# A change to a kernel

A Trainium2 kernel in raw Bass. Each change is traced through the code before it is run; then its result is given, and at the end why.

## The inputs

From the reference program:

~~~python
kernel_name = 'mk_gnn_resnorm_d4_gnn_r16_f676d5'
~~~

The reference program's inputs, by name, type and shape:

~~~text
x: float32 [6250, 16]
src: int32 [200000]
dst: int32 [200000]
edge_attr_16: float32 [200000, 16]
edge_weight: float32 [200000]
edge_weight1: float32 [200000, 1]
L1_gnn_W_msg: float32 [16, 256]
L1_gnn_b_msg: float32 [256]
L1_gnn_W_attn: float32 [16, 256]
L1_gnn_b_attn: float32 [256]
L2_gnn_W: float32 [16, 16]
L2_gnn_b: float32 [16]
L3_gnn_eps1: float32 []
L3_gnn_w1a: float32 [16, 16]
L3_gnn_b1a: float32 [16]
L3_gnn_w1b: float32 [16, 16]
L3_gnn_b1b: float32 [16]
L3_gnn_eps2: float32 []
L3_gnn_w2a: float32 [16, 16]
L3_gnn_b2a: float32 [16]
L3_gnn_w2b: float32 [16, 16]
L3_gnn_b2b: float32 [16]
~~~

## The kernel

This version passes the check below. Parts that the changes do not touch are left out, as marked.

~~~python
import concourse.bass as bass
from concourse import mybir
from contextlib import ExitStack
P = 128
N, E, D = 6250, 200000, 16
U = 28
R = 16
# ... lines 8 to 14 stand in the diff
NG = K // U
AG = K // G
SL = (NB + 1) // 2
NS = 2 * SL
DD = D * D
TW = 2 * DD
# ... lines 21 to 25 left out
DC = 7
Q = 7
QW = Q * D
DW = DC * D
NCH = NB // DC
PB = 4
F = D + 1
FROM = (0, 6, 10)
# ... lines 34 to 41 stand in the diff
BF = mybir.dt.bfloat16
HF = mybir.dt.float16
I32 = mybir.dt.int32
ALU = mybir.AluOpType
ACT = mybir.ActivationFunctionType
AX = mybir.AxisListType
def gnn_program(nc, x, src_in, dst_in, ew_in, ew1_in, ef_in, att_w, ident, dense_w, biases, eps, out):
    es = ExitStack()
    def sb(name, shape, dt=FP):
        return es.enter_context(nc.sbuf_tensor(name, shape, dt))
    def sem(name):
        return es.enter_context(nc.semaphore(name))
    def ring(name):
        return [sem(f"{name}_{i}") for i in range(2)]
    def dram(name, shape):
        return nc.dram_tensor(name, shape, FP).ap()
    with es:
        feat = [x] + [dram(f"feat{i}", (NN, D)) for i in range(1, 5)]
        run_tab = [dram(f"run_tab{i}", (P * K, D)) for i in range(4)]
        state_tab = [dram(f"state_tab{t}", (P * K, DD)) for t in range(2)]
        top_tab = dram("top_tab", (P * AG, DD))
        quot_tab = nc.dram_tensor("quot_tab", (K, P), HF).ap()
        src = nc.dram_tensor("src_sorted", (P, K), I32).ap()
        dst = nc.dram_tensor("dst_sorted", (P + 2, K), I32).ap()
        ew, ew1, ef = dram("ew_sorted", (P, K)), dram("ew1_sorted", (P, K)), dram("ef_sorted", (P, K * F))
        place_tab = dram("place_tab", (NN, 1))
        idm = sb("idm", [P, P])
# ... lines 69 to 85 left out
        fidx = sb("fidx", [P, 3], I32)
        frow = sb("frow", [P, P])
        rows = sb("rows", [P, 4, P])
        flag = sb("flag", [P, 1], I32)
        place = sb("place", [P, NB])
        below = sb("below", [P, NB])
        lower = sb("lower", [P, P])
        loweri = sb("loweri", [P, P], I32)
        key = sb("key", [P, 2], I32)
        rec = sb("rec", [P, 2 + F])
        got_place = sb("got_place", [P, 1])
        tcol = sb("tcol", [P, 6])
        spot = sb("spot", [P, 3], I32)
        sidx = sb("sidx", [P, K], I32)
        cidx = sb("cidx", [P, 2, A], I32)
# ... lines 101 to 104 left out
        pring = sb("pring", [P, 2], I32)
        parts = sb("parts", [P, NB, 3, D], BF)
        amask = sb("amask", [P, R, Q])
        tailT = sb("tailT", [D, P])
        carryT = sb("carryT", [D, P])
        lead = sb("lead", [P, D])
        lead2 = sb("lead2", [P, D])
# ... lines 112 to 143 stand in the diff
        quotf = flat[:, 0:K]
        quot_src = flat[:, K:2 * K]
        compared = flat[:, 0:NS * P].rearrange("p (b q) -> p b q", b=NS)
# ... lines 147 to 153 stand in the diff
        got = sb("got", [P, NB, D])
        nt = sb("nt", [P, NB, D])
        nu = sb("nu", [P, NB, D])
        tT = nt[:].rearrange("p b c -> p (b c)")[:, 0:6 * P].rearrange("p (t q) -> p t q", q=P)
        cT = nu[:].rearrange("p b c -> p (b c)")[:, 0:6 * P].rearrange("p (t q) -> p t q", q=P)
        bd = sb("bd", [P, 5, DW])
        bias = sb("bias", [P, 5, D])
        epsb = sb("epsb", [P, 2])
        st1 = sb("st1", [P, NB])
        st2 = sb("st2", [P, NB])
# ... lines 164 to 169 stand in the diff
        s_zero = sem("s_zero")
        s_copy = sem("s_copy")
        s_part = sem("s_part")
        s_total = sem("s_total")
        s_flag = sem("s_flag")
# ... lines 175 to 194 left out
        s_loop = sem("s_loop")
# ... lines 196 to 218 left out
        s_acted = sem("s_acted")
        s_ln = sem("s_ln")
# ... lines 221 to 224 left out
        narrow = {k: ring(f"n_{k}") for k in NARROW}
        a_idx = ring("a_idx")
        a_ef = ring("a_ef")
        a_got = ring("a_got")
        a_z = ring("a_z")
# ... lines 230 to 240 stand in the diff
        AHALF = AG // 2
        block = es.enter_context(nc.Block())
        @block.sync
        def _(sp):
            def narrow_pass(n):
                q, done = narrow, n * HALF
                table = run_tab[n].rearrange("(p k) c -> p (k c)", p=P)
                def load_quot(g, s):
                    sp.dma_start(quot[:, s, :], quot_tab.rearrange("k q -> (k q)")[bass.ds((g * U + A) * P, R * P)]
                                 .partition_broadcast(P)).then_inc(q["quot"][s], 16)
                def round_(j, more_first, more_second):
                    for s in range(2):
                        sp.wait_ge(q["run"][s], done + j + 1)
# ... lines 254 to 256 left out
                        if (more_first, more_second)[s]:
                            sp.wait_ge(q["hot"][1 - s], done + j + 1 + s)
                            sp.sem_inc(s_sp, 1)
                            load_quot(2 * j + 3 + s, 1 - s)
                if n < 2:
                    sp.dma_start(wts, (ew, ew1)[n]).then_inc(s_wts, 16)
# ... lines 263 to 267 left out
                sp.wait_ge(q["hot"][0], done + 1)
                load_quot(2, 0)
                with sp.Fori(0, HALF - 2) as j:
# ... lines 271 to 277 left out
            def attention_moves(features):
                states = [table.rearrange("(p k) c -> p k c", p=P) for table in state_tab]
                tops = top_tab.rearrange("(p g) c -> p (g c)", p=P)
                def load(g, s):
                    sp.dma_start(aidx[:, s, :], src[:, bass.ds(g * G, G)]).then_inc(a_idx[s], 16)
                    sp.dma_start(efs[:, s, :], features[:, bass.ds(g * (G * F), G * F)]).then_inc(a_ef[s], 16)
                def load_after(j, s):
                    sp.wait_ge(a_z[s], j)
# ... lines 286 to 298 stand in the diff
                    for s in range(2):
                        if more:
                            load_after(j + 2, s)
                        put_states(j, s)
# ... lines 303 to 308 left out
                with sp.Fori(0, AHALF - 2) as j:
                    round_(j, True)
                round_(AHALF - 2, False)
                put_states(AHALF - 1, 0)
                put_top(AHALF - 1, 1)
                put_states(AHALF - 1, 1)
            def sort():
                with sp.Fori(1, P + 1) as r:
# ... lines 317 to 321 left out
                with sp.Fori(0, K) as k:
                    with nc.allow_non_contiguous_dma(reason="one edge of each slice"):
                        for dest, source in ((key[:, 0:1], dst_in[1:P + 1, bass.ds(k, 1)]), (key[:, 1:2], src_in[:, bass.ds(k, 1)]),
                                             (rec[:, 0:1], ew_in[:, bass.ds(k, 1)]), (rec[:, 1:2], ew1_in[:, bass.ds(k, 1)]),
                                             (rec[:, 2:2 + F], ef_in[:, bass.ds(k * F, F)])):
                            sp.dma_start(dest, source).then_inc(q_raw, 16)
# ... lines 328 to 332 left out
            for dest, source in ((src, src_in), (ew, ew_in), (dst, dst_in), (ew1, ew1_in)):
                sp.dma_start(dest, source).then_inc(s_copy, 16)
# ... lines 335 to 358 left out
        def _(pool):
# ... lines 360 to 365 left out
            def narrow_pass(n, table):
                q, done = narrow, n * HALF
                used = q["mul"] if n < 2 else q["run"]
                def round_(j, first, slice_):
                    for s in range(2):
                        pool.wait_ge(q["idx"][s], done + j + 1)
                        if not first:
                            pool.wait_ge(used[s], done + j)
                        pool.sem_inc(s_pool, 1)
                        for u in range(A):
                            blocks = u * RB // A
                            if blocks:
                                pool.wait_ge(q["pick"][s], (done + j) * RB + blocks)
                                pool.sem_inc(s_pool, 1)
                            gather(msg[:, s, u, :], table, cidx[:, s, u:u + 1]).then_inc(q["got"][s], 16)
                        if slice_:
                            pool.wait_ge(s_pidx[s], j + 1)
                            pool.sem_inc(s_pool, 1)
                            gather(slices[:, s, :], dst, pring[:, s:s + 1]).then_inc(s_slice[s], 16)
# ... lines 385 to 395 left out
                for s in range(2):
                    pool.wait_ge(q["put"][s], 16 * (done + HALF))
# ... lines 398 to 404 left out
            def attention():
                def fetch(j, s, first):
                    pool.wait_ge(a_idx[s], 16 * (j + 1))
                    if not first:
                        pool.wait_ge(a_z[s], j)
# ... lines 410 to 417 left out
                for s in range(2):
                    pool.wait_ge(a_put[s], 32 * AHALF)
                pool.wait_ge(a_top, 16 * AG)
                pool.wait_ge(s_tail, 2)
                for t in range(2):
                    gather(st[:, 0, 0, t * DD:(t + 1) * DD], state_tab[t], fidx[:, 0:1]).then_inc(s_fixed, 16)
                gather(smax[:, 0, :], top_tab, fidx[:, 1:2]).then_inc(s_fixed, 16)
                pool.wait_ge(s_lead, 2)
                for t in range(2):
                    scatter(state_tab[t], fidx[:, 0:1], st[:, 0, 1, t * DD:(t + 1) * DD]).then_inc(s_fixed, 16)
                pool.wait_ge(s_fixed, 16 * 7)
                for c in range(NCH):
                    if c >= len(nodes):
                        pool.wait_ge(s_attu, c - len(nodes) + 1)
                        pool.sem_inc(s_pool, 1)
                    for b in range(DC):
                        for t in range(2):
                            gather(nodes[c % len(nodes)][:, b, t, :], state_tab[t],
                                   endi[:, c * DC + b:c * DC + b + 1]).then_inc(s_att[c], 16)
            def one(table):
                return table.rearrange("p (k c) -> (p k) c", c=1)
            def sort():
                pool.iota(loweri[:], [[1, P]], base=0, channel_multiplier=-1).then_inc(q_place, 1)
                pool.wait_ge(q_placed, 16)
                with pool.Fori(0, K) as k:
# ... lines 443 to 451 left out
                    scatter(ef.rearrange("p (k c) -> (p k) c", c=F), spot[:, 0:1], rec[:, 2:2 + F]).then_inc(q_put[2], 16)
# ... lines 453 to 458 left out
            pool.memset(wsb[:], 0.0).then_inc(s_zero, 1)
            pool.memset(ones[:], 1.0).then_inc(s_zero, 1)
            pool.iota(nidi[:, 0:NS], [[1, NS]], base=-1, channel_multiplier=NB).then_inc(s_iota, 1)
# ... lines 462 to 478 left out
        def _(act):
            acted = [0]
            def asked(dest, source, func):
                acted[0] += 1
                act.wait_ge(s_asked, acted[0])
                nc.scalar.activation(dest, source, func).then_inc(s_acted, 1)
            def dense(i):
                act.wait_ge(s_dtr, i + 1)
                nc.scalar.activation(vT[0:DW, 0:PB, :], ps[0:DW, 0, 0:PB * P].rearrange("p (c q) -> p c q", q=P), ACT.Copy)
                nc.scalar.activation(vT[0:DW, PB:NCH, :], ps[0:DW, 1, 0:(NCH - PB) * P].rearrange("p (c q) -> p c q", q=P),
                                     ACT.Copy).then_inc(s_dcp, 1)
# ... lines 490 to 495 left out
            act.dma_start(idm[:], ident).then_inc(s_const, 16)
# ... lines 497 to 509 left out
            act.dma_start(quot_tab.rearrange("(c r) q -> r c q", r=DW), quotT[0:DW]).then_inc(s_quots, 16)
# ... lines 511 to 514 left out
            for i in range(D):
                c = sum(i >= start for start in NEW[1:3])
                act.dma_start(wsb[(i - FROM[c]) * F:(i - FROM[c] + 1) * F, c, (i - NEW[c]) * 2 * D:(i - NEW[c] + 1) * 2 * D],
                              att_w[:, i * 2 * D:(i + 1) * 2 * D]).then_inc(s_w, 16)
            q = narrow
            def next_indices(g, s):
                nc.scalar.activation(cidx[:, s, :], sidx[:, bass.ds(g * U, A)], ACT.Copy).then_inc(q["idx"][s], 1)
# ... lines 522 to 525 left out
            def index_pass(n):
                for s in range(2):
                    next_indices(s, s)
                with act.Fori(0, HALF - 1) as j:
# ... lines 530 to 537 left out
            act.wait_ge(s_sidx, 16)
            for s in range(2):
                next_indices(s, s)
            with act.Fori(0, HALF - 1) as j:
# ... lines 542 to 587 stand in the diff
            asked(st3[:], st2[:], ACT.Sqrt)
            for n in (2, 3):
                index_pass(n)
                dense(2 * n - 3)
                dense(2 * n - 2)
            asked(nu[:], nt[:], ACT.Exp)
            asked(st2[:], st1[:], ACT.Ln)
            asked(st3[:], st2[:], ACT.Sqrt)
        @block.tensor
        def _(pe):
            def carry(i, tails):
                pe.wait_ge(s_tail, 1 + i)
                for c, tail in enumerate(tails):
                    w = tail.shape[1]
                    last = nc.tensor.transpose(ps[0:w, c // PB, (c % PB) * P:(c % PB + 1) * P], tail, idm[:])
                last.then_inc(s_turn, 1)
                pe.wait_ge(s_car, 1 + i)
                for c, tail in enumerate(tails):
                    w = tail.shape[1]
                    source = cT[:, c, :] if w == P else carryT[:]
                    last = nc.tensor.transpose(ps[:, 2 + c // PB, (c % PB) * P:(c % PB) * P + w], source, idm[0:w, 0:w])
                last.then_inc(s_back, 1)
            def dense(i, w, v):
                pe.wait_ge(s_din, i + 1)
                for c in range(NCH):
                    last = nc.tensor.transpose(ps[0:DW, c // PB, (c % PB) * P:(c % PB + 1) * P],
                                               v[:, c * DC:(c + 1) * DC, :].rearrange("p b c -> p (b c)"), idm[:])
                last.then_inc(s_dtr, 1)
                pe.wait_ge(s_dcp, i + 1)
                for c in range(NCH):
                    last = nc.tensor.matmul(ps[:, 2 + c // PB, (c % PB) * DW:(c % PB + 1) * DW], vT[0:DW, c, :], bd[0:DW, w, :],
                                            start=True, stop=True)
                last.then_inc(s_dmm, 1)
            def narrow_pass(n):
                q, done = narrow, n * HALF
                pe.wait_ge(s_parts, n + 1)
                def fetch(j, s, first):
                    pe.wait_ge(q["hot"][s], done + j + 1)
                    if not first:
                        pe.wait_ge(q["read"][s], done + j)
                    for t in range(R):
                        for m in range(Q):
                            for part in range(3):
                                last = nc.tensor.matmul(
# ... lines 632 to 634 left out
                        if t % TB == TB - 1:
                            last.then_inc(q["pick"][s], 1)
# ... lines 637 to 639 left out
                with pe.Fori(1 if n == 0 else 0, HALF) as j:
# ... lines 641 to 645 left out
            nc.tensor.matmul(ps[:, 5, 0:1], ones[:], fcol[:, 4:5], start=True, stop=True).then_inc(s_total, 1)
            pe.wait_ge(s_flag, 1)
            unsorted = pe.value_load(flag[0:1, 0:1], min_val=0, max_val=P * K)
            with pe.If(unsorted > 0):
                with pe.Fori(0, K) as k:
                    pe.wait_ge(q_diag, k + 1)
                    nc.tensor.matmul(ps[:, 5, 0:P], ones[:], diag[:, 0, :], start=True, stop=True).then_inc(q_all, 1)
            pe.end_ifs()
            pe.wait_ge(s_quot, 1)
            for c in range(K // DW):
                last = nc.tensor.transpose(ps[0:DW, c // PB, (c % PB) * P:(c % PB + 1) * P], quotf[:, c * DW:(c + 1) * DW], idm[:])
            last.then_inc(s_quot, 1)
            pe.wait_ge(s_diag, 1)
            nc.tensor.matmul(ps[:, 4, 0:3 * P], ones[:], diag[:].rearrange("p a q -> p (a q)"), start=True, stop=True).then_inc(s_rows, 1)
            tail = [run[:, 1, U - 1, :]]
# ... lines 661 to 693 stand in the diff
            dense(0, 0, nt)
            narrow_pass(2)
            carry(3, tail)
            dense(1, 1, nt)
# ... lines 698 to 703 left out
        def _(dve):
# ... lines 705 to 718 left out
            def wide(ap):
                return ap.unsqueeze(2).to_broadcast([P, ap.shape[1], D])
            def everywhere(row):
                return row.unsqueeze(1).to_broadcast([P, NB, D])
            def tt(dest, a, b, op):
                return v.tensor_tensor(dest, a, b, op)
            asks = [0]
            def ask(ins):
                asks[0] += 1
                ins.then_inc(s_asked, 1)
                dve.wait_ge(s_acted, asks[0])
# ... lines 730 to 740 left out
            def sort():
# ... lines 742 to 763 left out
                with dve.Fori(0, K) as k:
                    q_start()
                    dve.wait_ge(q_load, k + 1)
                    node, rank, equals, new, last = (tcol[:, c:c + 1] for c in range(5))
                    after(v.tensor_copy(node, key[:, 0:1]))
                    v.tensor_scalar(diag[:, 0, :], idm[:], node, None, ALU.mult).then_inc(q_diag, 1)
# ... lines 770 to 780 left out
                    tt(spot[:, 2:3], last, node, ALU.add).then_inc(q_spot, 1)
# ... lines 782 to 792 left out
            v.tensor_copy(flag[:], ps[:, 5, 0:1]).then_inc(s_flag, 1)
# ... lines 794 to 812 left out
            for b in range(4):
                chunks = min(PB, K // DW - b * PB)
                last = v.tensor_copy(quotT[0:DW, b * PB:b * PB + chunks, :],
                                     ps[0:DW, b, 0:chunks * P].rearrange("p (c q) -> p c q", q=P))
            last.then_inc(s_quot, 1)
            first = dstf[:, 1:2]
# ... lines 819 to 823 left out
            v.tensor_scalar(diag[:, 2, :], idm[:], fcol[:, 1:2], None, ALU.mult).then_inc(s_diag, 1)
# ... lines 825 to 846 left out
            def narrow_pass(n):
                q, done = narrow, n * HALF
                most = n == 1
                mask = neg if most else keep
                def one_hots(j, s, first):
                    dve.wait_ge(q["quot"][s], 16 * (done + j + 1))
                    if not first:
                        dve.wait_ge(q["pick"][s], (done + j) * RB)
                    for m in range(Q):
                        last = v.tensor_scalar(hot[s][:, m, :], quot[:, s, :], count[:, 0, m:m + 1], None, ALU.is_equal)
                    last.then_inc(q["hot"][s], 1)
                def pick(j, s):
                    hold(tt(amask[:], rem[:, bass.ds((2 * j + s) * U + A, R)].unsqueeze(2).to_broadcast([P, R, Q]),
                            count[:, 1, :].unsqueeze(1).to_broadcast([P, R, Q]), ALU.is_equal))
                    dve.wait_ge(q["pick"][s], (done + j + 1) * RB)
                    tt(picked, slot[s][:, 0:R, 0:QW].rearrange("p r (q c) -> p r q c", c=D),
                       amask[:].unsqueeze(3).to_broadcast([P, R, Q, D]), ALU.mult).then_inc(q["read"][s], 1)
                    dve.wait_ge(q["read"][s], done + j + 1)
                    hold(v.tensor_reduce(msg[:, s, A:U, :], picked.rearrange("p r q c -> p r c q"), AX.X, ALU.add))
                def round_(j, more, first, slice_=False, next_=False):
                    loop_start()
                    for s in range(2):
# ... lines 869 to 873 left out
                        dve.wait_ge(q["got"][s], (done + j + 1) * (16 * A))
                        values = msg
                        if n < 2:
# ... lines 877 to 879 left out
                            dve.wait_ge(q["act"][s] if n == 0 else q["mul"][s], done + j + 1)
                        if not first:
                            dve.wait_ge(q["put"][s], 16 * (done + j))
                        for c in range(D):
                            last = v.tensor_tensor_scan(run[:, s, :, c], mring[:, s, :], values[:, s, :, c], run[:, 1 - s, U - 1, c:c + 1],
                                                        ALU.add if most else ALU.mult, ALU.max if most else ALU.add)
                        last.then_inc(q["run"][s], 1)
                        dve.wait_ge(q["run"][s], done + j + 1)
# ... lines 888 to 923 left out
                tt(lead2[:], lead[:], ps[:, 2, 0:D], ALU.max if most else ALU.add).then_inc(s_lead, 1)
                dve.wait_ge(s_node[n], 16 * NB)
            def layer_norm(dest, source):
                link(v.tensor_reduce(st1[:], source[:], AX.X, ALU.add))
                link(v.tensor_scalar(st1[:], st1[:], 1.0 / D, None, ALU.mult))
                link(tt(nt[:], source[:], wide(st1[:]), ALU.subtract))
# ... lines 930 to 933 left out
                return tt(dest[:], nt[:], wide(st3[:]), ALU.mult)
            def attention():
                link(v.memset(amax[:, 1, G - 1, :], 0.0))
                link(v.memset(st[:, 1, G - 1, 0:2 * DD], 0.0))
                def mark(ins):
                    looped[0] += 1
                    ins.then_inc(s_loop, 1)
                    return looped[0]
                def need(count):
                    dve.wait_ge(s_loop, count)
                def outer(j, s, first=False):
                    dve.wait_ge(a_ef[s], 16 * (j + 1))
                    dve.wait_ge(a_got[s], (j + 1) * (16 * G))
                    if not first:
                        dve.wait_ge(a_tr[s], j * G)
                    tt(z[:, s].rearrange("p g (i f) -> p g i f", f=F),
                       efs[:, s].rearrange("p (g f) -> p g f", f=F).unsqueeze(2).to_broadcast([P, G, D, F]),
                       hsrc[:, s].unsqueeze(3).to_broadcast([P, G, D, F]), ALU.mult).then_inc(a_z[s], 1)
# ... lines 952 to 1044 stand in the diff
                dve.wait_ge(s_turn, 2)
                link(v.tensor_copy(tT[:, 0:4, 1:P], ps[:, 0, :].rearrange("p (c q) -> p c q", q=P)[:, :, 0:P - 1]))
                for half in range(2):
                    m, c = tT[:, 4 + half, :], cT[:, 4 + half, :]
                    link(tt(m[:, 1:P], ps[:, 1, half * P:half * P + P - 1], rows[:, CONT_NEG, 1:P], ALU.add))
# ... lines 1050 to 1052 left out
                    link(tt(ab[:, half, 0, 1:P], ab[:, half, 0, 1:P], c[:, 1:P], ALU.subtract))
                    last = tt(ab[:, half, 1, :], m, c, ALU.subtract)
                    if half == 0:
                        link(last)
                ask(last)
                for t in range(4):
                    link(tt(tT[:, t, :], tT[:, t, :], ab[:, t % 2, 1, :], ALU.mult))
                    last = v.tensor_tensor_scan(cT[:, t, :], ab[:, t % 2, 0, :], tT[:, t, :], 0.0, ALU.mult, ALU.add)
# ... lines 1061 to 1067 stand in the diff
                link(tt(w[:, 0, :], top, most, ALU.subtract))
                ask(tt(w[:, 1, :], ps[:, 3, 0:DD], most, ALU.subtract))
                for t in range(2):
                    part = slice(t * DD, (t + 1) * DD)
                    link(tt(theirs[:, part], ps[:, 2, part], w[:, 1, :], ALU.mult))
                    link(tt(done[:, part], mine[:, part], w[:, 0, :], ALU.mult))
                link(tt(done[:, 0:2 * DD], done[:, 0:2 * DD], theirs, ALU.add))
                link(v.memset(nt[:, 0:1, :], 0.0))
                v.memset(nt[:, 0:1, :], 0.0).then_inc(s_lead, 1)
                def sums(c):
                    dve.wait_ge(s_att[c], 32 * DC)
                    b = nodes[c % len(nodes)][:, :, 0, :]
                    v.tensor_scalar(b, b, TINY, None, ALU.max).then_inc(s_asked, 1)
                sums(0)
                for c in range(NCH):
                    if c + 1 < NCH:
                        sums(c + 1)
# ... lines 1085 to 1091 stand in the diff
                    link(tt(total, weighted_sum, total, ALU.mult))
                    v.tensor_reduce(got[:, c * DC:(c + 1) * DC, :], total.rearrange("p b (i o) -> p b o i", o=D),
                                    AX.X, ALU.add).then_inc(s_attu, 1)
                dve.wait_ge(s_attu, NCH)
            products = [0]
            def dense(dest, ins, b, relu):
                ins.then_inc(s_din, 1)
                products[0] += 1
                dve.wait_ge(s_dmm, products[0])
                for half, (lo, hi) in enumerate(((0, PB * DC), (PB * DC, NB))):
                    link(tt(dest[:, lo:hi, :], ps[:, 2 + half, 0:(hi - lo) * D].rearrange("p (b c) -> p b c", c=D),
                            bias[:, b, :].unsqueeze(1).to_broadcast([P, hi - lo, D]), ALU.add))
                if relu:
                    link(v.tensor_scalar(dest[:], dest[:], 0.0, None, ALU.max))
# ... lines 1106 to 1124 left out
            for i, (own, dest) in enumerate(((xa, xb), (xb, got))):
# ... lines 1126 to 1133 left out
                if i == 0:
                    link(tt(dest[:], dest[:], wide(st1[:]), ALU.mult))
                    link(v.tensor_scalar(st2[:], bad[:], POISON, None, ALU.mult))
                    tt(dest[:], dest[:], wide(st2[:]), ALU.add).then_inc(s_feat, 1)
# ... lines 1138 to 1181 left out
~~~

## The check

Each version is built for the chip and then run in the instruction-level simulator with its race detector on. The run must end, and the outputs must be finite and agree with the reference within bounds. A version can fail by a data race, a semaphore race, a deadlock, NaN or inf, wrong values, a read of memory that it has not written, or a refusal by the build. The simulator fills memory that was never written with NaN and refuses most reads of bytes that still belong to an earlier tile. The race detector takes semaphore waits and drains, with what follows from them, as order. Queue order serves between TensorE's matmuls and transposes, except in the row-tile case below; on another engine it does not order a compute instruction's write after an earlier compute instruction's read, whatever the distance. It also counts as data races, when nothing orders them, two engines on one PSUM bank and 32-partition quadrant, reads included; two matmuls from different row tiles of one tiling mode into one bank and quadrant; and two Pool instructions in which different Q7 cores both read or both write the same 16 partitions, the cores being counted from each operand's start partition. A wait on an engine's compute instruction covers its earlier compute instructions. Most reads of SBUF or PSUM bytes last written under another tensor's name are refused, padding included.

## Change 1, to the kernel above

~~~diff
--- before.py
+++ after.py
@@ -8,7 +8,7 @@
 TB = 2
 RB = R // TB
 A = U - R
-G = 7
+G = 4
 K = -(-E // (P * 2 * U)) * 2 * U
 NB = -(-(N + 1) // P)
 NN = P * NB
@@ -34,8 +34,9 @@
 NEW = (0, 6, 12, D)
 CF = 6
 CW = CF * F
-HG = 4
-assert NB % 2 == 1 and SL < NG // 2 and NB % DC == 0 and K % (2 * G) == 0 and NG % 2 == 0 and G * D == DW and R % TB == 0
+HG = G // 2
+NEXP = 3
+assert NB % 2 == 1 and SL < NG // 2 and NB % DC == 0 and K % (2 * G) == 0 and NG % 2 == 0 and R % TB == 0 and 2 * G == 8
 CONT, BOTH, CONT_NEG, BOTH_NEG = range(4)
 assert NB == Q * Q and PB * QW <= 512 and R <= 4 * PB and K % DW == 0
 FP = mybir.dt.float32
@@ -112,32 +113,35 @@
         aidx = sb("aidx", [P, 2, G], I32)
         efs = sb("efs", [P, 2, G * F])
         hsrc = sb("hsrc", [P, 2, G, D])
-        z = sb("z", [P, 2, G, D * F])
-        zT = sb("zT", [P, 2, 3 * P])
+        z_room = sb("z_room", [P, 2 * DC * D * F])
+        z = z_room[:, 0:2 * G * D * F].rearrange("p (a g c) -> p a g c", a=2, g=G)
+        zT = sb("zT", [P, 3 * G, P])
         wsb = sb("wsb", [P, 3, CF * 2 * D])
         aring = sb("aring", [P, 2, 2, G])
-        dbuf = sb("dbuf", [P, 2, G + 1, DD])
-        wide_buf = sb("wide_buf", [P, (G + 1) * 2 * DD + 2 * G * DD])
-        bbuf = wide_buf[:, 0:(G + 1) * 2 * DD].rearrange("p (g t c) -> p g t c", t=2, c=DD)
-        mbuf = wide_buf[:, (G + 1) * 2 * DD:].rearrange("p (a g c) -> p a g c", a=2, c=DD)
-        amax = sb("amax", [P, 2, G, DD])
-        smax = sb("smax", [P, G - 1, DD])
-        spare = smax[:].rearrange("p g c -> p (g c)")
+        raw = sb("raw", [P, 2 * (DC + 1) * DD])
+        wide_buf = sb("wide_buf", [P, 2 * (2 * DC + 1) * DD])
+        amax_room = sb("amax_room", [P, 2 * DC * DD])
+        amax = amax_room[:, 0:2 * G * DD].rearrange("p (a g c) -> p a g c", a=2, g=G)
+        spare = sb("spare", [P, (DC - 1) * DD])
+        smax = spare[:, 0:G * DD].rearrange("p (g c) -> p g c", g=G)
+        egap = spare[:, G * DD:(G + 1) * DD]
         vT = spare[:, 0:NCH * P].rearrange("p (c q) -> p c q", q=P)
         diag = spare[:, NCH * P:(NCH + 3) * P].rearrange("p (a q) -> p a q", q=P)
-        wts = z[:].rearrange("p a g c -> p (a g c)")[:, 0:K]
-        st = sb("st", [P, 2, G, TW])
+        wts = z_room[:, 0:K]
+        flat = sb("flat", [P, 2 * DC * TW])
+        st = flat[:, 0:2 * G * TW].rearrange("p (a g c) -> p a g c", a=2, g=G)
+        ebuf = wide_buf[:, 2 * DD:(2 + G) * DD].rearrange("p (g c) -> p g c", g=G)
+        fixw = wide_buf[:, 0:2 * DD].rearrange("p (t c) -> p t c", t=2)
+        recip = raw[:, 0:2 * DC * DD].rearrange("p (a b c) -> p a b c", a=2, b=DC)
         stt = sb("stt", [P, 2, DD])
         ab = sb("ab", [P, 2, 2, P])
-        slices = amax[:].rearrange("p a g c -> p (a g c)")[:, 0:2 * K].rearrange("p (a k) -> p a k", a=2).bitcast(I32)
+        slices = amax_room[:, 0:2 * K].rearrange("p (a k) -> p a k", a=2).bitcast(I32)
         dsti = slices[:, 0, :]
         dstf = wide_buf[:, 0:K + 2]
         srci = slices[:, 1, :]
-        raw = dbuf[:].rearrange("p a g c -> p (a g c)")
         quot = raw[:, 0:R * P].bitcast(HF)[:, 0:2 * R * P].rearrange("p (a e) -> p a e", a=2)
         picked = raw[:, R * P:R * P + R * QW].rearrange("p (r q c) -> p r q c", q=Q, c=D)
         quotT = raw[:, 0:(K // DW) * P // 2].bitcast(HF).rearrange("p (c q) -> p c q", q=P)
-        flat = st[:].rearrange("p a g c -> p (a g c)")
         hot = [t[:, 0:Q * R * P // 2].bitcast(BF).rearrange("p (m e) -> p m e", m=Q)
                for t in (wide_buf, flat)]
         junk = sb("junk", [P, K])
@@ -147,7 +151,7 @@
         SW = DC * 2 * DD
         nodes = [t.rearrange("p (b t c) -> p b t c", t=2, c=DD) for t in
                  [wide_buf[:, i * SW:(i + 1) * SW] for i in range(2)] + [flat[:, i * SW:(i + 1) * SW] for i in range(2)]
-                 + [z[:].rearrange("p a g c -> p (a g c)")[:, 0:SW]]]
+                 + [z_room[:, 0:SW]]]
         x0 = sb("x0", [P, NB, D])
         xa = sb("xa", [P, NB, D])
         xb = sb("xb", [P, NB, D])
@@ -164,6 +168,8 @@
         st3 = sb("st3", [P, NB])
         bad = sb("bad", [P, NB])
         ps = es.enter_context(nc.psum_tensor("ps", [P, 8, 512], FP))
+        logits = [ps[:, s * G:(s + 1) * G, 0:DD] for s in range(2)]
+        msgs = [ps[:, s * G:(s + 1) * G, DD:2 * DD] for s in range(2)]
         slot = [ps[:, 4 * s:4 * s + 4, :].rearrange("p b (t c) -> p (b t) c", c=P) for s in range(2)]
         s_list = sem("s_list")
         s_const = sem("s_const")
@@ -230,11 +236,10 @@
         a_tr = ring("a_tr")
         a_trs = ring("a_trs")
         a_mm = ring("a_mm")
-        a_out = ring("a_out")
         a_d = ring("a_d")
         a_exp = ring("a_exp")
         a_w = ring("a_w")
-        a_st = ring("a_st")
+        a_sum = ring("a_sum")
         a_put = ring("a_put")
         a_top = sem("a_top")
         HALF = NG // 2
@@ -286,13 +291,13 @@
                     sp.sem_inc(s_sp, 1)
                     load(2 * j + s, s)
                 def put_states(j, s):
-                    sp.wait_ge(a_st[s], j + 1)
+                    sp.wait_ge(a_sum[s], (j + 1) * G)
                     sp.sem_inc(s_sp, 1)
                     for t in range(2):
                         sp.dma_start(states[t][:, bass.ds((2 * j + s) * G, G), :],
                                      st[:, s, :, t * DD:(t + 1) * DD]).then_inc(a_put[s], 16)
                 def put_top(j, s):
-                    sp.wait_ge(a_d[s], j + 1)
+                    sp.wait_ge(a_d[s], 2 * j + 2)
                     sp.sem_inc(s_sp, 1)
                     sp.dma_start(tops[:, bass.ds((2 * j + s) * DD, DD)], smax[:, 0, :]).then_inc(a_top, 16)
                 def round_(j, more):
@@ -542,46 +547,40 @@
                 tanh_round(j)
             tanh_round(HALF - 1, False)
             asked(st3[:], st2[:], ACT.Sqrt)
-            def copy_out(s, which, dest, lo, hi):
-                return nc.scalar.activation(
-                    dest[:, s, lo:hi, :].rearrange("p g (i o) -> p g i o", o=D),
-                    ps[:, lo:hi, :].rearrange("p g (i t o) -> p g i t o", t=2, o=D)[:, :, :, which, :], ACT.Copy)
-            def products(j, s, first):
+            def turned(j, s, k):
+                act.wait_ge(a_tr[s], j * G + k + 1)
+                nc.scalar.activation(zT[0:CW, 3 * k:3 * k + 3, :],
+                                     ps[0:CW, s * G + k, 0:3 * P].rearrange("p (c q) -> p c q", q=P), ACT.Copy).then_inc(a_trs[s], 1)
+            def weights(j, s, piece):
+                lo, hi = ((HG, G), (0, HG))[piece]
+                act.wait_ge(a_d[s], 2 * j + piece + 1)
+                nc.scalar.activation(ebuf[:, lo:hi, :], logits[s][:, lo:hi, :], ACT.Exp)
+                nc.scalar.activation(logits[s][:, lo:hi, :], logits[s][:, lo:hi, :], ACT.Exp).then_inc(a_exp[s], 1)
+                if piece:
+                    nc.scalar.activation(egap, egap, ACT.Exp).then_inc(a_exp[s], 1)
+            def group(j, s):
+                b, jb = 1 - s, j - 1 + s
                 for k in range(G):
-                    act.wait_ge(a_tr[s], j * G + k + 1)
-                    nc.scalar.activation(zT[0:CW, (s * G + k) % 2, :], ps[0:CW, G, 0:3 * P], ACT.Copy).then_inc(a_trs[s], 1)
-                    if k == HG:
-                        act.wait_ge(a_mm[s], j * 2 + 1)
-                        copy_out(s, 0, dbuf, 0, HG)
-                    if k == HG + 1 and not first:
-                        act.wait_ge(a_w[s], j)
-                    if k == HG + 1:
-                        copy_out(s, 1, mbuf, 0, HG).then_inc(a_out[s], 1)
-                act.wait_ge(a_mm[s], j * 2 + 2)
-                copy_out(s, 0, dbuf, HG, G)
-                copy_out(s, 1, mbuf, HG, G).then_inc(a_out[s], 1)
-            def weights(j, s):
-                act.wait_ge(a_d[s], j + 1)
-                nc.scalar.activation(bbuf[:, :, 0, :], dbuf[:, s], ACT.Exp).then_inc(a_exp[s], 1)
-            for s in range(2):
-                products(0, s, True)
-            for s in range(2):
-                weights(0, s)
-                products(1, s, False)
-            with act.Fori(1, AHALF - 1) as j:
+                    if k == G - 1:
+                        weights(jb, b, 0)
+                    turned(j, s, k)
+                weights(jb, b, 1)
+            for k in range(G):
+                turned(0, 0, k)
+            group(0, 1)
+            with act.Fori(1, AHALF) as j:
                 for s in range(2):
-                    weights(j, s)
-                    products(j + 1, s, False)
-            for s in range(2):
-                weights(AHALF - 1, s)
+                    group(j, s)
+            for piece in range(2):
+                weights(AHALF - 1, 1, piece)
             asked(ab[:], ab[:], ACT.Exp)
-            asked(bbuf[:, 0], bbuf[:, 0], ACT.Exp)
+            asked(fixw, fixw, ACT.Exp)
             for c in range(NCH):
                 acted[0] += 1
                 act.wait_ge(s_asked, acted[0])
-                nc.scalar.activation(dbuf[:, c % 2, 0:DC, :], nodes[c % len(nodes)][:, :, 0, :], ACT.Ln).then_inc(s_ln, 1)
+                nc.scalar.activation(recip[:, c % 2], nodes[c % len(nodes)][:, :, 0, :], ACT.Ln).then_inc(s_ln, 1)
                 act.wait_ge(s_ln, c + 1)
-                nc.scalar.activation(dbuf[:, c % 2, 0:DC, :], dbuf[:, c % 2, 0:DC, :], ACT.Exp, scale=-1.0).then_inc(s_acted, 1)
+                nc.scalar.activation(recip[:, c % 2], recip[:, c % 2], ACT.Exp, scale=-1.0).then_inc(s_acted, 1)
             asked(st3[:], st2[:], ACT.Sqrt)
             index_pass(1)
             dense(0)
@@ -661,33 +660,35 @@
             narrow_pass(0)
             carry(0, tail)
             pe.wait_ge(s_w, 16 * (5 * DC + D))
-            def turn(j, s, k):
+            def turn(j, s, k, first):
+                if k == 0:
+                    pe.wait_ge(a_z[s], j + 1)
+                if not first:
+                    pe.wait_ge(a_sum[s], (j - 1) * G + k + 1)
                 for c in range(3):
-                    last = nc.tensor.transpose(ps[0:CW, G, c * P:(c + 1) * P], z[:, s, k, FROM[c] * F:FROM[c] * F + CW], idm[:])
+                    last = nc.tensor.transpose(ps[0:CW, s * G + k, c * P:(c + 1) * P], z[:, s, k, FROM[c] * F:FROM[c] * F + CW], idm[:])
                 last.then_inc(a_tr[s], 1)
-            def group(j, s, old):
-                pe.wait_ge(a_z[s], j + 1)
-                if old:
-                    pe.wait_ge(a_trs[1 - s], (j + s) * G)
-                turn(j, s, 0)
-                for k in range(G):
-                    pe.wait_ge(a_trs[s], j * G + k + 1)
-                    if k + 1 < G:
-                        turn(j, s, k + 1)
-                    if old and k in (0, HG):
-                        pe.wait_ge(a_out[1 - s], (j + s) * 2 - (1 if k == 0 else 0))
-                    for c in range(3):
-                        w = (NEW[c + 1] - NEW[c]) * 2 * D
-                        last = nc.tensor.matmul(ps[:, k, NEW[c] * 2 * D:NEW[c] * 2 * D + w],
-                                                zT[0:CW, (s * G + k) % 2, c * P:(c + 1) * P], wsb[0:CW, c, 0:w], start=True, stop=True)
-                    if k in (HG - 1, G - 1):
-                        last.then_inc(a_mm[s], 1)
+            def product(j, s, k):
+                pe.wait_ge(a_trs[s], j * G + k + 1)
+                for c in range(3):
+                    n = NEW[c + 1] - NEW[c]
+                    last = nc.tensor.matmul(ps[:, s * G + k, :].rearrange("p (t i o) -> p i t o", t=2, o=D)[:, NEW[c]:NEW[c + 1]],
+                                            zT[0:CW, 3 * k + c, :],
+                                            wsb[0:CW, c, 0:n * 2 * D].rearrange("p (i t o) -> p i t o", t=2, o=D),
+                                            start=True, stop=True)
+                last.then_inc(a_mm[s], 1)
+            def group(j, s, first):
+                turn(j, s, 0, first)
+                for k in range(1, G):
+                    turn(j, s, k, first)
+                    product(j, s, k - 1)
+                product(j, s, G - 1)
             pe.wait_ge(s_feat, 1)
-            group(0, 0, False)
-            group(0, 1, True)
+            for s in range(2):
+                group(0, s, True)
             with pe.Fori(1, AHALF) as j:
                 for s in range(2):
-                    group(j, s, True)
+                    group(j, s, False)
             carry(1, [st[:, 1, G - 1, c * P:(c + 1) * P] for c in range(4)] + [amax[:, 1, G - 1, c * P:(c + 1) * P] for c in range(2)])
             narrow_pass(1)
             carry(2, tail)
@@ -952,93 +953,105 @@
                 def ring_copy(j, s):
                     return v.tensor_copy(aring[:, s], resets[:, :, bass.ds((2 * j + s) * G, G)])
                 def running_max(j, s, k):
-                    if k == 0:
-                        dve.wait_ge(a_out[s], j * 2 + 1)
-                    if k == HG:
-                        dve.wait_ge(a_out[s], j * 2 + 2)
+                    dve.wait_ge(a_mm[s], j * G + k + 1)
                     return mark(v.scalar_tensor_tensor(amax[:, s, k, :], amax[:, 1 - s, G - 1, :] if k == 0 else amax[:, s, k - 1, :],
-                                                       aring[:, s, 0, k:k + 1], dbuf[:, s, k, :], ALU.add, ALU.max))
+                                                       aring[:, s, 0, k:k + 1], logits[s][:, k, :], ALU.add, ALU.max))
                 def segment_max(s, k):
                     return mark(v.scalar_tensor_tensor(smax[:, k, :], amax[:, s, G - 1, :] if k == G - 2 else smax[:, k + 1, :],
                                                        aring[:, s, 0, k + 1:k + 2], amax[:, s, k, :], ALU.add, ALU.max))
-                def last_difference(s):
-                    tt(dbuf[:, s, G - 1, :], dbuf[:, s, G - 1, :], amax[:, s, G - 1, :], ALU.subtract)
-                def differences(s, last):
-                    need(last)
-                    tt(dbuf[:, s, 0:G - 1, :], dbuf[:, s, 0:G - 1, :], smax[:], ALU.subtract)
-                    v.scalar_tensor_tensor(dbuf[:, s, G, :], amax[:, 1 - s, G - 1, :], aring[:, s, 0, 0:1], smax[:, 0, :],
-                                           ALU.add, ALU.subtract).then_inc(a_d[s], 1)
-                def weighted(j, s):
-                    dve.wait_ge(a_exp[s], j + 1)
-                    tt(bbuf[:, 0:G, 1, :], mbuf[:, s], bbuf[:, 0:G, 0, :], ALU.mult).then_inc(a_w[s], 1)
-                def rescaled(s):
+                def differences(s, lo, hi):
+                    top = amax[:, s, lo:hi, :] if lo == G - 1 else smax[:, lo:hi, :]
+                    return tt(logits[s][:, lo:hi, :], logits[s][:, lo:hi, :], top, ALU.subtract)
+                def gap(s):
+                    return v.scalar_tensor_tensor(egap, amax[:, 1 - s, G - 1, :], aring[:, s, 0, 0:1], smax[:, 0, :],
+                                                  ALU.add, ALU.subtract)
+                def weighted(j, s, piece):
+                    lo, hi = ((HG, G), (0, HG))[piece]
+                    dve.wait_ge(a_exp[s], j * NEXP + piece + 1)
+                    return tt(msgs[s][:, lo:hi, :], msgs[s][:, lo:hi, :], ebuf[:, lo:hi, :], ALU.mult).then_inc(a_w[s], 1)
+                def rescaled(j, s):
+                    dve.wait_ge(a_exp[s], j * NEXP + 3)
                     return mark(tt(stt[:], st[:, 1 - s, G - 1, 0:2 * DD].rearrange("p (t c) -> p t c", t=2),
-                                   bbuf[:, G, 0, :].unsqueeze(1).to_broadcast([P, 2, DD]), ALU.mult))
-                def running_sum(s, k):
+                                   egap.unsqueeze(1).to_broadcast([P, 2, DD]), ALU.mult))
+                def running_sum(j, s, k):
+                    bank = ps[:, s * G + k, :]
                     if k == 0:
-                        return tt(st[:, s, 0, 0:2 * DD].rearrange("p (t c) -> p t c", t=2), stt[:], bbuf[:, 0, :, :], ALU.add)
-                    return v.scalar_tensor_tensor(st[:, s, k, 0:2 * DD], st[:, s, k - 1, 0:2 * DD], aring[:, s, 1, k:k + 1],
-                                                  bbuf[:, k, :, :].rearrange("p t c -> p (t c)"), ALU.mult, ALU.add)
-                def maxima_turn(j, s, i):
-                    return running_max(j, s, i) if i < G else segment_max(s, 2 * G - 2 - i)
-                def step(j, s, last, ahead, jb_put):
+                        dve.wait_ge(a_w[s], 2 * j + 2)
+                        out = tt(st[:, s, 0, :], stt[:].rearrange("p t c -> p (t c)"), bank, ALU.add)
+                    else:
+                        dve.wait_ge(a_sum[s], j * G + k)
+                        out = v.scalar_tensor_tensor(st[:, s, k, :], st[:, s, k - 1, :], aring[:, s, 1, k:k + 1], bank,
+                                                     ALU.mult, ALU.add)
+                    out.then_inc(a_sum[s], 1)
+                def step(j, s, ahead, again, put_before):
                     b, jb = 1 - s, j - 1 + s
                     if ahead:
                         outer(jb + 1, b)
+                    weighted(jb, b, 0)
+                    if again:
+                        dve.wait_ge(a_sum[s], j * G)
+                    need(mark(ring_copy(j, s)))
                     m = running_max(j, s, 0)
-                    weighted(jb, b)
                     need(m)
                     m = running_max(j, s, 1)
-                    t = rescaled(b)
-                    for k in range(G - 1):
-                        need(m)
-                        m = maxima_turn(j, s, k + 2)
-                        need(t)
-                        if k == 0 and jb_put:
-                            dve.wait_ge(a_put[b], 32 * jb)
-                        t = mark(running_sum(b, k))
                     need(m)
-                    m = maxima_turn(j, s, G + 1)
-                    need(t)
-                    running_sum(b, G - 1).then_inc(a_st[b], 1)
+                    m = running_max(j, s, 2)
+                    weighted(jb, b, 1)
+                    r = rescaled(jb, b)
                     need(m)
-                    m = maxima_turn(j, s, G + 2)
-                    last_difference(s)
-                    for i in range(G + 3, 2 * G - 1):
-                        need(m)
-                        m = maxima_turn(j, s, i)
-                        if i == G + 3 and not last:
-                            ring_copy(jb + 1, b)
-                        if i == 2 * G - 3:
-                            dve.wait_ge(a_top, 16 * (2 * j + s))
-                    differences(s, m)
-                    dve.wait_ge(a_st[b], jb + 1)
+                    m = running_max(j, s, 3)
+                    need(r)
+                    if put_before:
+                        dve.wait_ge(a_put[b], 32 * jb)
+                    running_sum(jb, b, 0)
+                    need(m)
+                    m = segment_max(s, 2)
+                    running_sum(jb, b, 1)
+                    differences(s, 3, 4)
+                    need(m)
+                    m = segment_max(s, 1)
+                    running_sum(jb, b, 2)
+                    need(m)
+                    differences(s, 2, 3).then_inc(a_d[s], 1)
+                    dve.wait_ge(a_top, 16 * (2 * j + s))
+                    m = segment_max(s, 0)
+                    running_sum(jb, b, 3)
+                    need(m)
+                    gap(s)
+                    differences(s, 0, 2).then_inc(a_d[s], 1)
                 for s in range(2):
                     outer(0, s, True)
                 loop_start()
-                ring_copy(0, 0)
-                need(mark(ring_copy(0, 1)))
-                for i in range(2 * G - 1):
-                    last = maxima_turn(0, 0, i)
-                    need(last)
-                last_difference(0)
-                differences(0, last)
-                step(0, 1, False, True, False)
-                step(1, 0, False, True, False)
+                need(mark(ring_copy(0, 0)))
+                m = running_max(0, 0, 0)
+                for k in range(1, G):
+                    need(m)
+                    m = running_max(0, 0, k)
+                need(m)
+                differences(0, 3, 4)
+                for k in range(G - 2, -1, -1):
+                    m = segment_max(0, k)
+                    need(m)
+                differences(0, 2, 3).then_inc(a_d[0], 1)
+                gap(0)
+                differences(0, 0, 2).then_inc(a_d[0], 1)
+                dve.wait_ge(a_d[0], 2)
+                step(0, 1, True, False, False)
+                step(1, 0, True, True, False)
                 with dve.Fori(1, AHALF - 1) as j:
                     loop_start()
-                    step(j, 1, False, True, True)
-                    step(j + 1, 0, False, True, True)
+                    step(j, 1, True, True, True)
+                    step(j + 1, 0, True, True, True)
                 loop_start()
-                step(AHALF - 1, 1, True, False, True)
+                step(AHALF - 1, 1, False, True, True)
                 loop_start()
-                weighted(AHALF - 1, 1)
-                need(rescaled(1))
+                for piece in range(2):
+                    weighted(AHALF - 1, 1, piece)
+                need(rescaled(AHALF - 1, 1))
                 dve.wait_ge(a_put[1], 32 * (AHALF - 1))
-                for k in range(G - 1):
-                    need(mark(running_sum(1, k)))
-                running_sum(1, G - 1).then_inc(a_st[1], 1)
-                dve.wait_ge(a_st[1], AHALF)
+                for k in range(G):
+                    running_sum(AHALF - 1, 1, k)
+                dve.wait_ge(a_sum[1], AHALF * G)
                 for half in range(2):
                     link(v.memset(tT[:, 4 + half, 0:1], -BIG))
                 v.memset(tT[:, 0:4, 0:1], 0.0).then_inc(s_tail, 1)
@@ -1061,7 +1074,7 @@
                 last.then_inc(s_car, 1)
                 dve.wait_ge(s_back, 2)
                 dve.wait_ge(s_fixed, 16 * 5)
-                mine, done, w = st[:, 0, 0, :], st[:, 0, 1, :], bbuf[:, 0]
+                mine, done, w = st[:, 0, 0, :], st[:, 0, 1, :], fixw
                 top, most = smax[:, 0, :], smax[:, 1, :]
                 theirs = stt[:].rearrange("p t c -> p (t c)")
                 link(tt(most, top, ps[:, 3, 0:DD], ALU.max))
@@ -1085,7 +1098,7 @@
                     asks[0] += 1
                     dve.wait_ge(s_acted, asks[0])
                     total, weighted_sum = (nodes[c % len(nodes)][:, :, t, :] for t in range(2))
-                    r = dbuf[:, c % 2, 0:DC, :]
+                    r = recip[:, c % 2]
                     link(tt(total, total, r, ALU.mult))
                     link(v.tensor_scalar(total, total, -1.0, 2.0, ALU.mult, ALU.add))
                     link(tt(weighted_sum, weighted_sum, r, ALU.mult))
~~~

### Trace

1. The diff by hunk.
 - Constants: `G` 7 to 4, `HG` 2, `NEXP = 3`; the assert now wants `2 * G == 8`.
 - SBUF: `z_room`, `zT` (12 slots of 128), `raw`, `wide_buf`, `amax_room`, `spare`, `flat`; views `smax`, `egap`, `ebuf`, `fixw`, `recip`. `dbuf`, `bbuf`, `mbuf` go.
 - PSUM: views `logits` (columns 0:256) and `msgs` (256:512) over banks `s*G + k`, all eight.
 - Semaphores: `a_out` and `a_st` go, `a_sum` comes.
 - SP: `put_states` waits on `a_sum`, `put_top` on `a_d` at 2j+2.
 - ACT: `turned`, `weights` in two pieces, a new `group`; the tail uses `fixw` and `recip`.
 - PE: `turn`, `product`, `group`; the matmul output and moving operand are rearranged.
 - DVE: the maxima, differences, weighting and sums now work on PSUM; `step` is unrolled for G = 4.
 - Fix-up: `w` is `fixw`, `r` is `recip`.

2. Shapes. 2U = 56 and P*56 = 7168, so K = 28*56 = 1568. K % 8 = 0, AG = 392, AHALF = 196. `z_room` is 3808 words: `wts` needs 1568 and the fifth `nodes` entry 3584. `amax_room` is 3584 against 3136 for `slices`. `raw` is 4096 against 2048 + 1792. `wide_buf` is 7680 against 7168 for `hot` and for two `nodes` entries. `flat` is 7168, exactly two `nodes` entries. `spare` is 1536: `vT` plus `diag` take 1280, `smax` plus `egap` 1280. All fit. `zT` grows by 3072 bytes while `aidx`, `efs`, `hsrc` and `aring` shrink, so growth is small.

3. Operands. Each matmul writes one bank: n*2*16 columns, at most 192, through a stepped view over (i, t, o). `weighted` has one PSUM input (`msgs`) and `ebuf` in SBUF; `differences` has `logits` plus `smax` or `amax`; `running_sum` has one bank plus SBUF. The Trainium skill's limit of one PSUM tensor input on VectorE is kept. PSUM writes are fp32. Pool gets no PSUM operand. Legal.

4. PE to ACT to PE. `turn(0,0,k)` writes bank k, `turned` waits `a_tr[0] >= k+1` and copies to zT slots 3k..3k+2, and `product` waits `a_trs[0] >= k+1` before it overwrites bank k. Can `turned(0,1,k)` overwrite zT that `product(0,0,k)` still reads? It waits `a_tr[1] >= k+1`, signalled by a transpose queued after all of group (0,0)'s products. Closed. On trip j = 1, `turn(1,0,k)` waits `a_sum[0] >= k+1`, the sum that last reads bank k. On j = 195 it waits 194*4+k+1, which is group 194's sum. Closed.

5. Counts. `a_d` gets two per group; ACT waits 2j+1 and 2j+2. `a_exp` gets one in piece 0 and two in piece 1, three in all, matching `NEXP`; `weighted` waits 3j+1 and 3j+2, `rescaled` 3j+3. `a_w` gets two, and `running_sum` at k = 0 waits 2j+2. `a_sum` gets four. These agree.

6. Hang? In `step(0,1)`, DVE waits `a_tr[0] >= 4`, already delivered by the first group. `weighted(0,0,0)` needs ACT's `weights(0,0,0)`, issued at k = 3 of `group(0,1)` and needing `a_d[0] >= 1`, given in the DVE prologue. `running_max(0,1,2)` needs `product(0,1,2)`, which follows `turn(0,1,3)` and `turned(0,1,2)`. `running_max(0,1,3)` needs `turned(0,1,3)`, after `weights(0,0,0)`; neither waits on later DVE work. In the last `step(195,1)`, `outer` is skipped. No cycle appears.

7. Banks between ACT and DVE. Piece 0 of `weights` covers banks 2 and 3 of its group, released by `differences(s, 2, 3).then_inc(a_d[s], 1)`, whose completion also covers the earlier `differences(s, 3, 4)`. DVE then works on banks 0 and 1 in `differences(s, 0, 2)`. Piece 1 takes banks 0 and 1 after `a_d` reaches 2j+2, while `weighted` piece 0 uses 2 and 3. No cross-engine overlap.

8. Inside `weights`, on ACT alone:
 `nc.scalar.activation(ebuf[:, lo:hi, :], logits[s][:, lo:hi, :], ACT.Exp)`
 `nc.scalar.activation(logits[s][:, lo:hi, :], logits[s][:, lo:hi, :], ACT.Exp).then_inc(a_exp[s], 1)`
 The first reads columns 0:256 of banks 2 and 3 (j = 0, s = 0, piece 0). The second writes those same bytes. Is anything between them? The first carries no increment, and no `act.wait_ge` or drain stands between. The only wait is `act.wait_ge(a_d[s], 2 * j + piece + 1)`, before both. The check states that queue order on an engine other than TensorE does not order a write after an earlier read, whatever the distance. The Trainium skill's page on PSUM calls the ScalarE queue strict FIFO, but that is issue order; it is not a completion wait. The write after read is unordered, in both pieces of every group. The first instance is `weights(0, 0, 0)`, met by `group(0, 1)` at k = 3.

9. Does the code elsewhere order such pairs? In the `recip` tail, `act.wait_ge(s_ln, c + 1)` separates the Ln from the in-place Exp. The paired activations in `dense` write disjoint destinations. So `weights` is a real exception, not a habit of this kernel.

10. DVE's own hazards. `ring_copy(j, s)` overwrites `aring[s]`, read by the previous sums of s; `dve.wait_ge(a_sum[s], j * G)` covers them. `rescaled` reads `st[:, s, 3]`, covered by the same wait. `stt` is read by sum 0 after `need(r)`. In `gap`, `egap` is rewritten after `rescaled` was waited for through r. `segment_max(s, 0)` writes `smax[0]` after `a_top` reaches 16*(2j+s). `ebuf` is rewritten by ACT only after `a_d` from a DVE instruction queued behind both `weighted` calls. All closed.

11. Values. The in-place Exp makes the bank hold weights beside weighted messages, which is what `running_sum` adds over 512 columns. The arithmetic holds, so nothing earlier than the race is expected. `s_feat` and the carry waits stand before the first `turn`, so earlier PSUM users are past.

12. Weighing: one fault, present on every schedule, is the ACT write to `logits` in place behind an unwaited ACT read of the same PSUM bytes. Counts, banks across engines and sizes close. The forecast is a data race reported at the first `weights` call.

Verdict before the run: it fails with a data race (chance of passing: 8 in 100).

### Result

The version passed the check. It also gave the right result on a Trainium2 chip.

## Why change 1 passed

A near version failed with a data race:

~~~text
RaceCondition: Single-core race (core 0)
WRITE(aring) without proper synchronization with prior op READ(aring) which is DVE instruction #1769, but this WRITE is only synchronized with DVE instructions through #1768.
[cut]
~~~

From that version to this one:

~~~diff
--- before.py
+++ after.py
@@ -984,10 +984,10 @@
                                                      ALU.mult, ALU.add)
                     out.then_inc(a_sum[s], 1)
-                def step(j, s, ahead, put_before):
+                def step(j, s, ahead, again, put_before):
                     b, jb = 1 - s, j - 1 + s
                     if ahead:
                         outer(jb + 1, b)
                     weighted(jb, b, 0)
-                    if put_before:
+                    if again:
                         dve.wait_ge(a_sum[s], j * G)
                     need(mark(ring_copy(j, s)))
@@ -1037,12 +1037,12 @@
                 differences(0, 0, 2).then_inc(a_d[0], 1)
                 dve.wait_ge(a_d[0], 2)
-                step(0, 1, True, False)
-                step(1, 0, True, False)
+                step(0, 1, True, False, False)
+                step(1, 0, True, True, False)
                 with dve.Fori(1, AHALF - 1) as j:
                     loop_start()
-                    step(j, 1, True, True)
-                    step(j + 1, 0, True, True)
+                    step(j, 1, True, True, True)
+                    step(j + 1, 0, True, True, True)
                 loop_start()
-                step(AHALF - 1, 1, False, True)
+                step(AHALF - 1, 1, False, True, True)
                 loop_start()
                 for piece in range(2):
~~~

The tightest place is the reuse of `aring[:, s]`. In `step(1, 0)`, `ring_copy(1, 0)` overwrites `aring[:, 0]`, which `running_sum(0, 0, 3)` read late in `step(0, 1)`. Both run on DVE, and the check's rule is that DVE queue order does not order a write after an earlier read. At the end of `step(0, 1)`, the `need(m)` that follows covers `segment_max(1, 0)`, issued just before that sum, but not the sum.

`if again: dve.wait_ge(a_sum[s], j * G)` closes this. With j = 1 and G = 4 it waits for 4 on `a_sum[0]`, and the fourth increment is that of `running_sum(0, 0, 3)`. `step(0, 1)` passes `again` False because it makes the first copy into `aring[:, 1]`.

The near version used `put_before` for this wait, and `step(1, 0)` passed it False. The message fits: the prior read is #1769 and synchronization reaches #1768, likely `running_sum(0, 0, 3)` and `segment_max(1, 0)`. The printed part of the message names the buffer, the accesses, the engine and the ids, but no source line.

The pair of Exp instructions in `weights` was not reported. Likely the in-place Exp's own read of the same `logits` bytes becomes the read its write is checked against; no printed line or message proves this.

The trace in hindsight. Step 8 went wrong. It took `nc.scalar.activation(ebuf[:, lo:hi, :], logits[s][:, lo:hi, :], ACT.Exp)` and the in-place Exp behind it as an unordered read and write, and step 9 made that a certain fault. It applied the check's sentence without asking how an instruction that itself reads the bytes it writes is treated. The printed lines do show that the second Exp reads exactly the slice the first read. They do not show that this suffices, so the pair was a doubt and not a certain fault on every schedule, as step 12 ranked it. Step 9's comparison does not hold either: `act.wait_ge(s_ln, c + 1)` stands between the Ln that writes `recip` and the Exp that reads it, which is a read after a write, so it shows nothing about a write after an earlier read.

Step 10 reached the decisive line, `dve.wait_ge(a_sum[s], j * G)`, and closed it correctly. It did not trace the flag: `again` is False in `step(0, 1)` and True in `step(1, 0)`. Its remark that `stt` is read after `need(r)` orders only the read after the write. The next write is covered by the wait inside sum 1, `dve.wait_ge(a_sum[s], j * G + k)`, which waits for sum 0 to complete.

To carry over. When a two-slot buffer is refilled on the engine that reads it, match the wait before the refill, on its first reuse, to the last instruction that read the slot; do not borrow a flag meant for another buffer's first use.
